# A change to a kernel

A Trainium2 kernel in raw Bass. Each change is traced through the code before it is run; then its result is given, and at the end why.

## The inputs

From the reference program:

~~~python
kernel_name = 'mk_flamingo_gated_d1_seqx_r2_1efce2'
~~~

The reference program's inputs, by name, type and shape:

~~~text
x: float32 [16, 100, 512]
ctx_1024: float32 [16, 722, 512]
g_xattn: float32 [1]
g_ffn: float32 [1]
L0_xattn_w_sim: float32 [1536]
L0_xattn_b_sim: float32 [1]
L0_xattn_W_qv: float32 [2048, 512]
L0_xattn_b_qv: float32 [512]
L0_ffn_q_w: float32 [512, 512]
L0_ffn_q_b: float32 [512]
L0_ffn_k_w: float32 [512, 256]
L0_ffn_k_b: float32 [256]
L0_ffn_v_w: float32 [512, 256]
L0_ffn_v_b: float32 [256]
L0_ffn_o_w: float32 [512, 512]
L0_ffn_o_b: float32 [512]
L0_ffn_router_w: float32 [512, 8]
L0_ffn_router_b: float32 [8]
L0_ffn_w1: float32 [8, 512, 1024]
L0_ffn_b1: float32 [8, 1024]
L0_ffn_w2: float32 [8, 1024, 512]
L0_ffn_b2: float32 [8, 512]
~~~

## The kernel

This version passes the check below. Parts that the changes do not touch are left out, as marked.

~~~python
from collections import namedtuple
from contextlib import ExitStack
import numpy as np
import concourse.bass as bass
from concourse import mybir
F32 = mybir.dt.float32
F32R = mybir.dt.float32r
U32 = mybir.dt.uint32
ALU = mybir.AluOpType
ACT = mybir.ActivationFunctionType
AX = mybir.AxisListType
P = 128
B, S, D = 16, 100, 512
C = 722
KC = D // P
JC = -(-C // P)
JREST = C - (JC - 1) * P
NF = 3 * KC
NS = 2 * KC
H, KPH = 16, 16
LAT = H * KPH
HB = P // KPH
NB = LAT // P
HD = D // H
E, FF = 8, 2 * D
FC = FF // P
EPS = 1e-5
TOP = 2
TR = 256
TW = TR // P
NT = (TOP * B * S + E * (TR - 1)) // TR
NTE = -(-B * S // TR)
W1_ORDER = (*range(0, FC, 2), *range(1, FC, 2))
LIST = B * S + TR + 64
CLEARS = 12
CLEAR_ROWS = E * LIST // P // CLEARS
Stages = namedtuple("Stages", "cur prev route place ahead")
def chunk_rows(j):
    return P if j < JC - 1 else JREST
def apart(eng, done):
    eng.wait_ge(done, 1)
def over_batches(eng, step):
    step(0, 0)
    step(1, 1)
    with eng.Fori(1, B // 2 - 1) as i:
        step(2 * i, 0)
        step(2 * i + 1, 1)
    step(B - 2, 0)
    step(B - 1, 1)
def over_tiles(eng, step):
    step(0, 0, True)
    step(1, 1, True)
    with eng.Fori(1, NT // 2 - 1) as i:
        step(2 * i, 0, True)
        step(2 * i + 1, 1, True)
    step(NT - 2, 0, True)
    step(NT - 1, 1, False)
def over_attend_steps(eng, step):
    def flags(t):
        return Stages(cur=t < B, prev=1 <= t <= B, route=2 <= t <= B + 1, place=t >= 3, ahead=t + 1 < B)
    for t in range(4):
        step(t, t % 2, flags(t))
    with eng.Fori(2, B // 2 - 1) as i:
        step(2 * i, 0, flags(4))
        step(2 * i + 1, 1, flags(4))
    for t in range(B - 2, B + 3):
        step(t, t % 2, flags(t))
def build(nc, x, ctx_1024, g_xattn, g_ffn, w_sim, b_sim, W_qv, b_qv, q_w, q_b, k_w, k_b, v_w, v_b, o_w, o_b,
          router_w, router_b, w1, b1, w2, b2, out):
    stack = ExitStack()
    with stack:
        base = -(-nc.sbuf_base // 32) * 32
        cursor = [base]
        def place(name, shape, dt=F32):
            size = int(np.prod(shape[1:])) * 4
            t = nc.alloc_sbuf_tensor_at(name, shape, dt, offset=cursor[0])
            cursor[0] += -(-size // 32) * 32
            return t
        def sem(name):
            return stack.enter_context(nc.semaphore(name))
# ... lines 81 to 109 left out
        before = place("before", [P, P])
# ... lines 111 to 116 left out
        x_row = place("x_row", [S, B, TOP])
        run = place("run", [P, E])
        out_row = place("out_row", [S, B])
        pad_row = place("pad_row", [P, 1])
        item = [place(f"item{i}", [S, TOP, 2]) for i in range(2)]
        plan_i = place("plan_i", [1, 2 * NT], U32)
        hcb = [place(f"hcb{i}", [P, KC]) for i in range(2)]
        zeros = place("zeros", [P, D])
        x_all = place("x_all", [S, B, D])
        region_a = cursor[0]
        W_hc = place("W_hc", [P, KC, D])
        W_bar = place("W_bar", [P, KC, D])
        Wh = place("Wh", [P, NS, D], F32R)
        Wl = place("Wl", [P, NS, D], F32R)
        fT = place("fT", [P, B, 2 * KC, S])
        region_s = cursor[0]
        wstage = [place(f"wstage{i}", [P, D]) for i in range(2)]
        region_b = cursor[0]
        ctx = [place(f"ctx{i}", [P, JC, D]) for i in range(2)]
        ctxT = place("ctxT", [P, KC, C])
        hc = place("hc", [S, D])
        aT = place("aT", [P, KC, S])
        prob = place("prob", [S, C])
        probT = place("probT", [P, JC, S])
        w1_b = place("w1_b", [S, D])
        junk = place("junk", [S, D])
        end = cursor[0]
        cursor[0] = region_b
        wqk = place("wqk", [P, KC, 2 * LAT])
        wv = place("wv", [P, KC, LAT])
        fh = [place(f"fh{i}", [P, NF, S], F32R) for i in range(2)]
        fl = [place(f"fl{i}", [P, NF, S], F32R) for i in range(2)]
        prod = place("prod", [P, KC, S])
        We = place("We", [P, KC, D])
        Weh = place("Weh", [P, KC, D], F32R)
        Wel = place("Wel", [P, KC, D], F32R)
        diag = place("diag", [S, S])
        scaled = place("scaled", [P, KC, S])
        b_qv_b = place("b_qv_b", [S, D])
        y_b = place("y_b", [S, D])
        end = max(end, cursor[0])
        cursor[0] = region_s
        wo = place("wo", [P, NB, D])
        cursor[0] = region_a
        hs = place("hs", [S, D])
        hsT = place("hsT", [P, KC, S])
        qT = place("qT", [P, NB, S])
        KTm = place("KTm", [P, NB, HB, S])
        V = [place(f"V{i}", [S, H, KPH + 1]) for i in range(2)]
        att = [place(f"att{i}", [S, HB, S]) for i in range(2)]
        attT = [place(f"attT{i}", [S, HB, S]) for i in range(2)]
        smax = [place(f"smax{i}", [S, HB]) for i in range(2)]
        den = place("den", [S, H])
# ... lines 170 to 217 left out
        row_i = [place(f"row_i{i}", [P, TW, 1], U32) for i in range(2)]
        end = max(end, cursor[0])
        assert end <= nc.sbuf_usable_end, (end, nc.sbuf_usable_end)
        lists = nc.dram_tensor("lists", [E * LIST, D], F32).ap()
        items = nc.dram_tensor("items", [E * LIST, 2], F32).ap()
        total = nc.dram_tensor("total", [P + B * S, D], F32).ap()
        b1_rows = nc.dram_tensor("b1_rows", [E, P, FC], F32).ap()
        bank = [stack.enter_context(nc.psum_tensor(f"bank{i}", [P, 512], F32)) for i in range(6)]
        pair = stack.enter_context(nc.psum_tensor("pair", [P, 2, 512], F32))
# ... lines 227 to 238 left out
        out_stored = sem("out_stored")
        pool_const = sem("pool_const")
        w_split = sem("w_split")
        gate_done = sem("gate_done")
        dve_step = sem("dve_step")
        mv_done = sem("mv_done")
        var_done = sem("var_done")
        rstd_done = sem("rstd_done")
        hc_ready = sem("hc_ready")
        rowsim_done = sem("rowsim_done")
        hq_half = sem("hq_half")
        hcT_ps = sem("hcT_ps")
        hcT_sb = sem("hcT_sb")
        aT_ready = sem("aT_ready")
        ctxT_ps = sem("ctxT_ps")
        ctxT_even = sem("ctxT_even")
        ctxT_odd = sem("ctxT_odd")
        sim_done = sem("sim_done")
        max_done = sem("max_done")
        exp_done = sem("exp_done")
        inv_done = sem("inv_done")
        prob_done = sem("prob_done")
        probT_ps = sem("probT_ps")
        probT_sb = sem("probT_sb")
        hq_ps = sem("hq_ps")
        hq_sb = sem("hq_sb")
        pool_a = sem("pool_a")
        pool_b = sem("pool_b")
        pool_c = sem("pool_c")
        pool_exp = sem("pool_exp")
        pool_d = sem("pool_d")
        pool_ps = sem("pool_ps")
        diag_done = sem("diag_done")
        eb_done = sem("eb_done")
# ... lines 273 to 369 left out
        N_CONSTS = 3 + E + H
        N_CROSS = 6
        NPOOL = 19
        N_ATTW = 3 * KC + 1
        @block.sync
        def _(sp):
            with nc.allow_non_contiguous_dma(reason="short vectors laid over partitions"):
                def load_x(g):
                    sp.dma_start(x_all[:, 4 * g:4 * g + 4, :], x_v[:, 4 * g:4 * g + 4, :]).then_inc(x_loaded[g], 16)
                load_x(0)
                for dst, src in ((w1_b[:, :], w_sim[0:D].partition_broadcast(S)),
# ... lines 381 to 384 left out
                                 (g_b[:, 1:2], g_ffn.partition_broadcast(P))):
                    sp.dma_start(dst, src).then_inc(cross_consts_loaded, 16)
                n = 0
                def const(dst, src):
                    nonlocal n
                    n += 1
                    sp.dma_start(dst, src).then_inc(consts_loaded, 16)
                def load_ctx(b, p):
                    full = (JC - 1) * P
                    even = JREST - JREST % 16
                    for half, done in enumerate((hq_half, hq_ps)):
# ... lines 396 to 401 left out
                        sp.dma_start(ctx[p][0:even, JC - 1, cols], ctx_1024[b, full:full + even, cols]) \
                            .then_inc(ctx_loaded[p], 16)
                        sp.dma_start(ctx[p][even:JREST, JC - 1, cols], ctx_1024[b, full + even:C, cols]) \
                            .then_inc(ctx_loaded[p], 16)
                load_ctx(0, 0)
                for g in range(1, 4):
                    load_x(g)
                load_ctx(1, 1)
                for dst, part in ((W_hc, 0), (W_bar, 3)):
                    sp.dma_start(dst[:, :, :], W_qv[part * D:(part + 1) * D, :].rearrange("(c p) n -> p c n", p=P)) \
                        .then_inc(W_hc_loaded, 16)
                const(router_wT[:, :, :], router_w.rearrange("(c p) e -> p c e", p=P))
# ... lines 414 to 437 left out
                with sp.Fori(0, CLEARS) as i:
                    sp.dma_start(cleared[:, bass.ds(i * CLEAR_ROWS, CLEAR_ROWS), :],
                                 zeros[:, :].rearrange("p (o n) -> p o n", o=1).to_broadcast([P, CLEAR_ROWS, D])) \
                        .then_inc(lists_cleared, 16)
                sp.dma_start(items.rearrange("(p r) n -> p (r n)", p=P), zeros[:, 0:2 * E * LIST // P]) \
                    .then_inc(lists_cleared, 16)
                sp.wait_ge(w_split, 2 * NS)
# ... lines 445 to 451 left out
                sp.wait_ge(base_done, B)
                sp.dma_start(total[P:P + B * S, :].rearrange("(b s) d -> s b d", b=B), x_all[:, :, :]) \
                    .then_inc(base_stored, 16)
                sp.dma_start(total[0:P, :], zeros[:, :]).then_inc(base_stored, 16)
                sp.wait_ge(plan_done, 1)
                def tile_expert(t):
                    return sp.value_load(plan_i[0:1, bass.ds(t, 1)], min_val=0, max_val=E - 1)
                def tile_row_of(t):
                    return sp.value_load(plan_i[0:1, bass.ds(NT + t, 1)], min_val=0, max_val=E * LIST - TR)
                def load_rows(row):
                    sp.dma_start(xs[:, :, :], lists[bass.ds(row, TR), :].rearrange("(w p) n -> p w n", p=P)) \
                        .then_inc(xs_loaded, 16)
                def load_items(row, p):
                    sp.dma_start(item_t[p][:, :, :], items[bass.ds(row, TR), :].rearrange("(w p) n -> p w n", p=P)) \
                        .then_inc(items_loaded[p], 16)
                def load_w1(e):
                    for a in range(2):
                        sp.dma_start(raw1[:, :, :].rearrange("p (c a) n -> p c a n", c=KC)[:, :, a, :],
                                     w1[bass.ds(e, 1)].rearrange("o (c p) n -> p (o c) n", p=P)[:, :, a * D:(a + 1) * D]) \
                            .then_inc(raw1_loaded[a], 16)
                def load_biases(e, p):
                    sp.dma_start(b1_t[p][:, :], b1_rows[bass.ds(e, 1)].rearrange("o p f -> (o p) f")) \
                        .then_inc(bias_loaded[p], 16)
                    sp.dma_start(b2_t[p][:, :], b2[bass.ds(e, 1), :].to_broadcast([P, D])).then_inc(bias_loaded[p], 16)
                def load_w2(e):
                    sp.dma_start(raw2[:, :, :], w2[bass.ds(e, 1)].rearrange("o (c p) n -> p (o c) n", p=P)) \
                        .then_inc(raw2_loaded, 16)
                e0 = tile_expert(0)
                for i in range(2):
                    sp.wait_ge(scattered[i], TOP * B * 16)
                row0 = tile_row_of(0)
                load_rows(row0)
                load_w1(e0)
                load_items(row0, 0)
                load_biases(e0, 0)
                load_w2(e0)
                def tile(t, p, more):
                    if more:
                        e = tile_expert(t + 1)
                        sp.wait_ge(xT_ps, TW * (t + 1))
                        row = tile_row_of(t + 1)
                        load_rows(row)
                        sp.wait_ge(w1l_done, (t + 1) * FC)
                        load_w1(e)
                        sp.wait_ge(y_weighted, TW * t + 2)
                        load_items(row, 1 - p)
                        load_biases(e, 1 - p)
                        sp.wait_ge(w2l_done, (t + 1) * FC + 1)
# ... lines 500 to 510 left out
        def _(pool):
            n = 0
            def own(ins):
                nonlocal n
                n += 1
                ins.then_inc(pool_const, 1)
                pool.wait_ge(pool_const, n)
# ... lines 518 to 533 left out
            own(pool.affine_select(out=before_e[:, :, :], in_=before_e[:, :, :], compare_op=ALU.is_gt, fill=0.0,
                                   base=0, pattern=[[1, E], [-1, E]], channel_multiplier=0))
            for dst, count, step in ((tile_row, NTE, TR), (list_row, E, LIST), (tile_no, NT, 1)):
                own(pool.iota(dst[:, :], pattern=[[step, count]], base=0, channel_multiplier=0,
                              allow_small_or_imprecise_dtypes=True))
            own(pool.iota(out_row[:, :], pattern=[[S, B]], base=P, channel_multiplier=1,
# ... lines 540 to 542 left out
            own(pool.memset(run[:, :], 0.0))
            own(pool.memset(zeros[:, :], 0.0))
            for k, (first, end) in enumerate(((0, 4), (4, B))):
                pool.wait_ge(var_done, k + 1)
                pool.tensor_tensor(rstd[:, first:end], var_eps[:, first:end], minus_half[0:S, first:end], ALU.pow) \
                    .then_inc(rstd_done, 1)
            with pool.Fori(0, NS // 2) as m:
# ... lines 550 to 552 left out
                for i in range(2):
                    pool.wait_ge(wstage_loaded[i], k * 8 + 16)
                    pool.tensor_copy(Wh[:, k + i, :], wstage[i][:, :]).then_inc(w_split, 1)
                    pool.wait_ge(w_split, k * 2 + 2 * i + 1)
                    pool.tensor_tensor(Wl[:, k + i, :], wstage[i][:, :], Wh[:, k + i, :].bitcast(F32), ALU.subtract) \
                        .then_inc(w_split, 1)
                pool.wait_ge(w_split, k * 2 + 4)
            pool.wait_ge(W_hc_loaded, 32)
            def effective_w(b, p):
                for c in range(KC):
                    pool.wait_ge(W_scaled, KC * b + c + 1)
                    pool.tensor_tensor(We[:, c, :], We[:, c, :], W_hc[:, c, :], ALU.add).then_inc(We_done, 1)
# ... lines 565 to 577 left out
                    pool.indirect_dma_start(items[:, :], bass.IndirectOffsetOnAxis(ap=x_row_i[TOP * (b % 2) + k][:, :], axis=0),
                                            item[b % 2][:, k, :], None).then_inc(scattered[b % 2], 16)
            pool.wait_ge(base_stored, 32)
            for t in range(NT):
                for w in range(TW):
                    pool.wait_ge(y_weighted, TW * t + w + 3)
                    if t + w > 0:
                        pool.wait_ge(added[1 - w], (t + w) * 16)
                    pool.indirect_dma_start(total[:, :], bass.IndirectOffsetOnAxis(ap=row_i[t % 2][:, w, :], axis=0),
                                            y_t[w][:, :], None, compute_op=ALU.add).then_inc(added[w], 16)
        @block.scalar
        def _(act):
            act.wait_ge(cross_consts_loaded, N_CROSS * 16)
            act.preload_act_table(ACT.Exp)
            act.activation(tg[:, :], g_b[:, :], ACT.Tanh).then_inc(gate_done, 1)
            def evac_ctxT(nb, chunks):
                for j in chunks:
                    act.wait_ge(ctxT_ps, nb * JC + j + 1)
                    r = chunk_rows(j)
                    act.activation(ctxT[:, :, j * P:j * P + r],
                                   bank[1 + j % 4][:, :].rearrange("p (c n) -> p c n", c=KC)[:, :, 0:r],
                                   ACT.Copy).then_inc(ctxT_even, 1)
            evac_ctxT(0, (0, 2, 4))
            def cross(b, p):
                last = isinstance(b, int) and b == B - 1
                apart(act, pool_const)
                act.wait_ge(max_done, b + 1)
                act.wait_ge(probT_ps, 2 * b)
                act.activation(prob[:, :].rearrange("s (u n) -> s u n", u=2), pair[0:S, :, 0:C // 2], ACT.Exp,
                               bias=nmax_all[:, bass.ds(b, 1)],
                               accum_out=psum_row[:, :]).then_inc(exp_done, 1)
                if not last:
                    evac_ctxT(b + 1, (0, 2))
                for u in range(2):
                    act.wait_ge(probT_ps, 2 * b + u + 1)
                    act.wait_ge(hq_ps, b)
                    act.activation(probT[:, 3 * u:3 * u + 2, :],
                                   pair[:, u, 0:2 * S].rearrange("p (c s) -> p c s", c=2), ACT.Copy)
                    r = chunk_rows(3 * u + 2)
                    act.activation(probT[0:r, 3 * u + 2, :], pair[0:r, u, 2 * S:3 * S], ACT.Copy) \
                        .then_inc(probT_sb, 1)
                if not last:
                    evac_ctxT(b + 1, (4,))
                else:
                    act.wait_ge(pool_c, 1)
                    act.activation(pool_e[:, :], pool_e[:, :], ACT.Exp).then_inc(pool_exp, 1)
                apart(act, pool_const)
                act.wait_ge(hq_ps, b + 1)
                act.activation(fT[:, b, KC:2 * KC, :], bank[5][:, 0:KC * S].rearrange("p (c s) -> p c s", c=KC),
                               ACT.Copy).then_inc(hq_sb, 1)
            over_batches(act, cross)
            def round_first(nb, q):
                if not (isinstance(nb, int) and nb < 2):
                    act.wait_ge(y_done, nb - 1)
                apart(act, pool_const)
                act.wait_ge(hq_sb, nb + 1)
                act.activation(fh[q][:, 0:2 * KC, :], fT[:, nb, :, :], ACT.Copy).then_inc(fh_lowhalf, 1)
            def scale_w(nb, q):
                act.wait_ge(hcb_done, nb + 1)
                if not (isinstance(nb, int) and nb == 0):
                    act.wait_ge(Wel_done, KC * nb)
                for c in range(KC):
                    act.activation(We[:, c, :], W_bar[:, c, :], ACT.Copy, scale=hcb[q][:, c:c + 1]) \
                        .then_inc(W_scaled, 1)
            def round_second(nb, q):
                act.wait_ge(prod_done, nb + 1)
                act.activation(fh[q][:, 2 * KC:NF, :], prod[:, :, :], ACT.Copy).then_inc(fh_highhalf, 1)
            act.wait_ge(pool_d, 1)
            act.wait_ge(W_hc_loaded, 32)
# ... lines 647 to 649 left out
            def project(b, p):
                if not (isinstance(b, int) and b == 0):
                    act.wait_ge(y_done, b)
                for c in range(KC):
                    act.wait_ge(We_done, KC * b + c + 1)
                    act.activation(Weh[:, c, :], We[:, c, :], ACT.Copy).then_inc(Weh_done, 1)
                if not (isinstance(b, int) and b == B - 1):
                    round_first(b + 1, 1 - p)
                    round_second(b + 1, 1 - p)
                    scale_w(b + 1, 1 - p)
            over_batches(act, project)
            def attT_to_sbuf(b, u):
                act.wait_ge(attT_ps, 2 * b + u + 1)
                act.activation(attT[u][:, :, :].rearrange("s (u h) n -> s u h n", u=2),
                               pair[0:S, :, 0:4 * S].rearrange("s u (h n) -> s u h n", h=4), ACT.Copy) \
                    .then_inc(attT_sb, 1)
            def exponentials(t, u):
                act.wait_ge(sub_done, 2 * t + u + 1)
                act.activation(att[u][:, :, :], att[u][:, :, :], ACT.Exp, scale=float(KPH) ** -0.5) \
                    .then_inc(att_exp, 1)
            def hsT_to_sbuf(b):
                act.wait_ge(hsT_ps, b + 1)
                act.activation(hsT[:, :, :], bank[4][:, 0:KC * S].rearrange("p (c s) -> p c s", c=KC), ACT.Copy) \
                    .then_inc(hsT_sb, 1)
            hsT_to_sbuf(0)
            def attend(t, p, do):
                if do.route:
                    act.wait_ge(mT_ps, t - 1)
                    act.activation(mT[:, :, :], bank[0][:, 0:KC * S].rearrange("p (c s) -> p c s", c=KC), ACT.Copy) \
                        .then_inc(mT_sb, 1)
                if do.prev:
# ... lines 681 to 689 left out
                if do.prev:
                    act.wait_ge(aoT_ps, t)
                    act.activation(aoT[:, :, :], aoT_bank.rearrange("p (g s) -> p g s", g=NB), ACT.Copy) \
                        .then_inc(aoT_sb, 1)
                if do.ahead:
# ... lines 695 to 702 left out
            def high_w1(t):
                act.wait_ge(h_ps, t * FC + 1)
                for i in W1_ORDER:
                    if i < 2:
                        act.wait_ge(raw1_loaded[i], (t + 1) * 16)
                    act.activation(w1h[:, i // 2, (i % 2) * D:(i % 2 + 1) * D], raw1[:, i, :], ACT.Copy) \
                        .then_inc(w1h_done, 1)
            def high_rows(t, p):
                act.wait_ge(xT_ps, TW * (t + 1))
                for w in range(TW):
                    act.activation(mTh[p][:, :, w * P:(w + 1) * P], bank[2 + w][:, :].rearrange("p (c n) -> p c n", c=KC),
                                   ACT.Copy).then_inc(mTh_done, 1)
            high_rows(0, 0)
            high_w1(0)
            def tile(t, p, more):
# ... lines 718 to 720 left out
                for f in range(FC):
                    act.activation(w2h[:, f, :], raw2[:, f, :], ACT.Copy).then_inc(w2h_done, 1)
                    act.wait_ge(h_ps, t * FC + f + 2)
                    act.wait_ge(h1l_done, t * FC + f + 1)
# ... lines 725 to 731 left out
        def _(pe):
            pe.wait_ge(pool_const, NPOOL)
            def pool_step(n):
                if n == 1:
                    pe.wait_ge(pool_a, 1)
                    nc.tensor.transpose(bank[0][0:B, 0:S], rmax[:, :], ident[0:S, 0:S]).then_inc(pool_ps, 1)
                elif n == 2:
                    pe.wait_ge(pool_b, 1)
                    nc.tensor.transpose(bank[0][0:S, 0:B], pool_maxb[:, :], ident[0:B, 0:B]).then_inc(pool_ps, 1)
                else:
                    pe.wait_ge(pool_exp, 1)
                    nc.tensor.matmul(bank[0][:, 0:B], ones[0:S, :], pool_e[:, :], start=True, stop=True) \
                        .then_inc(pool_ps, 1)
            def hc_transposes(nb):
                pe.wait_ge(hc_ready, nb + 1)
                pe.wait_ge(aT_ready, nb)
                for c in range(KC):
                    t = nc.tensor.transpose(bank[0][:, c * S:(c + 1) * S], hc[:, c * P:(c + 1) * P], ident[0:S, 0:S])
                t.then_inc(hcT_ps, 1)
            def ctx_transposes(nb, p, chunks):
                pe.wait_ge(ctx_loaded[p], (nb - p) * 48 + 96)
                for j in chunks:
                    r = chunk_rows(j)
                    pe.wait_ge(ctxT_odd if j % 2 else ctxT_even, nb * (JC // 2) + j // 4)
                    for c in range(KC):
                        t = nc.tensor.transpose(bank[1 + j % 4][:, c * P:c * P + r], ctx[p][0:r, j, c * P:(c + 1) * P],
                                                ident[0:r, 0:r])
                    t.then_inc(ctxT_ps, 1)
            ctx_transposes(0, 0, range(JC))
            hc_transposes(0)
            def cross(b, p):
                last = isinstance(b, int) and b == B - 1
                pe.wait_ge(aT_ready, b + 1)
                pe.wait_ge(ctxT_even, (b + 1) * (JC // 2))
                pe.wait_ge(ctxT_odd, (b + 1) * (JC // 2))
                pe.wait_ge(probT_sb, 2 * b)
                for u in range(2):
                    for c in range(KC):
                        t = nc.tensor.matmul(pair[0:S, u, 0:C // 2], aT[:, c, :], ctxT[:, c, u * (C // 2):(u + 1) * (C // 2)],
                                             start=(c == 0), stop=(c == KC - 1))
                t.then_inc(sim_done, 1)
                if not last:
                    ctx_transposes(b + 1, 1 - p, range(4))
                    hc_transposes(b + 1)
                pe.wait_ge(prob_done, b + 1)
                for u in range(2):
                    for i in range(3):
                        j = 3 * u + i
                        r = chunk_rows(j)
                        t = nc.tensor.transpose(pair[0:r, u, i * S:(i + 1) * S], prob[:, j * P:j * P + r],
                                                ident[0:S, 0:S])
                    t.then_inc(probT_ps, 1)
                if not last:
                    ctx_transposes(b + 1, 1 - p, range(4, JC))
                pe.wait_ge(probT_sb, 2 * b + 2)
                pe.wait_ge(hq_sb, b)
                for c in range(KC):
                    if last and c > 0:
                        pool_step(c)
                    for j in range(JC):
                        r = chunk_rows(j)
                        t = nc.tensor.matmul(bank[5][:, c * S:(c + 1) * S], ctx[p][0:r, j, c * P:(c + 1) * P],
                                             probT[0:r, j, :], start=(j == 0), stop=(j == JC - 1))
                    if c == KC // 2 - 1:
                        t.then_inc(hq_half, 1)
                t.then_inc(hq_ps, 1)
            over_batches(pe, cross)
            def weights_of(nb):
                pe.wait_ge(diag_done, nb + 1)
                nc.tensor.matmul(bank[2][:, 0:S], ones[0:S, :], diag[:, :], start=True, stop=True).then_inc(eb_done, 1)
            weights_of(0)
            def project(b, p):
                pe.wait_ge(w_split, 2 * NS)
                pe.wait_ge(fh_highhalf, b + 1)
                pe.wait_ge(fl_highhalf, b + 1)
                if not (isinstance(b, int) and b < 2):
                    pe.wait_ge(y_biased, b - 1)
                if not (isinstance(b, int) and b == B - 1):
                    weights_of(b + 1)
                for k in (*range(KC, NF), *range(KC)):
                    if k >= KC:
                        wh, wl = Wh[:, k - KC, :], Wl[:, k - KC, :]
                    else:
                        pe.wait_ge(Weh_done, KC * b + k + 1)
                        pe.wait_ge(Wel_done, KC * b + k + 1)
                        wh, wl = Weh[:, k, :], Wel[:, k, :]
                    nc.tensor.matmul(bank[p][0:S, :], fl[p][:, k, :], wh, start=(k == KC), stop=False)
                    nc.tensor.matmul(bank[p][0:S, :], fh[p][:, k, :], wl, start=False, stop=False)
                    t = nc.tensor.matmul(bank[p][0:S, :], fh[p][:, k, :], wh, start=False, stop=(k == KC - 1))
                t.then_inc(y_done, 1)
            over_batches(pe, project)
            def att_transposes(b, u):
                pe.wait_ge(att_exp, 2 * b + u + 1)
                if not (isinstance(b, int) and b == 0 and u == 0):
                    pe.wait_ge(attT_sb, 2 * b + u)
                for h in range(HB):
                    m = nc.tensor.transpose(pair[0:S, h // 4, (h % 4) * S:(h % 4 + 1) * S], att[u][:, h, :],
                                            ident[0:S, 0:S])
                m.then_inc(attT_ps, 1)
            def scores(t, u):
                pe.wait_ge(q_sb, t + 1)
                pe.wait_ge(k_sb, 2 * t + u + 1)
                for i in range(2):
                    m = nc.tensor.matmul(bank[2 * u + i][0:S, 0:4 * S], qT[:, u, :],
                                         KTm[:, u, 4 * i:4 * i + 4, :].rearrange("p h s -> p (h s)"),
                                         start=True, stop=True)
                m.then_inc(sc_ps, 1)
            def mix(b, p, u):
                pe.wait_ge(attT_sb, 2 * b + u + 1)
                for h in range(HB * u, HB * (u + 1)):
                    m = nc.tensor.matmul(ao_bank[:, h * (KPH + 1):(h + 1) * (KPH + 1)], attT[u][:, h % HB, :],
                                         V[p][:, h, :], start=True, stop=True)
                return m
            def hs_transposes(b):
                pe.wait_ge(hs_ready, b + 1)
                if not (isinstance(b, int) and b == 0):
                    pe.wait_ge(q_sb, b)
                    pe.wait_ge(k_sb, 2 * b)
                for c in range(KC):
                    m = nc.tensor.transpose(bank[4][:, c * S:(c + 1) * S], hs[:, c * P:(c + 1) * P], ident[0:S, 0:S])
                m.then_inc(hsT_ps, 1)
# ... lines 853 to 934 left out
            def rows_of(t):
                pe.wait_ge(xs_loaded, (t + 1) * 16)
                for w in range(TW):
                    for c in range(KC):
                        m = nc.tensor.transpose(bank[2 + w][:, c * P:(c + 1) * P], xs[:, w, c * P:(c + 1) * P],
                                                ident[:, :])
                    m.then_inc(xT_ps, 1)
            rows_of(0)
            def tile(t, p, more):
                pe.wait_ge(mTh_done, TW * (t + 1))
                pe.wait_ge(mTl_done, TW * (t + 1))
                for f in range(FC):
# ... lines 947 to 950 left out
                    for c in range(KC):
                        wh, wl = (w[:, c, f * P:(f + 1) * P] for w in (w1h, w1l))
                        nc.tensor.matmul(bank[f % 2][:, 0:TR], wl, mTh[p][:, c, :], start=(c == 0), stop=False)
                        nc.tensor.matmul(bank[f % 2][:, 0:TR], wh, mTl[p][:, c, :], start=False, stop=False)
                        m = nc.tensor.matmul(bank[f % 2][:, 0:TR], wh, mTh[p][:, c, :], start=False,
                                             stop=(c == KC - 1))
                    m.then_inc(h_ps, 1)
                if more:
                    rows_of(t + 1)
                for w in range(TW):
                    pe.wait_ge(y_sb, TW * t + w + 1)
                    for f in range(FC):
# ... lines 963 to 965 left out
                        hh, hl = (h[:, f, w * P:(w + 1) * P] for h in (h1h, h1l))
                        nc.tensor.matmul(bank[4 + w][:, :], hl, w2h[:, f, :], start=(f == 0), stop=False)
                        nc.tensor.matmul(bank[4 + w][:, :], hh, w2l[:, f, :], start=False, stop=False)
                        m = nc.tensor.matmul(bank[4 + w][:, :], hh, w2h[:, f, :], start=False, stop=(f == FC - 1))
                    m.then_inc(o_ps, 1)
            over_tiles(pe, tile)
        @block.vector
        def _(dve):
            n = 0
            def own(ins):
                nonlocal n
                n += 1
                ins.then_inc(dve_step, 1)
                dve.wait_ge(dve_step, n)
            def row_stats(first, end):
                for b in range(first, end):
                    ins = dve.bn_aggr(mv[:, b, :], stats[:, b, :])
                own(ins)
                dve.tensor_scalar(var_eps[:, first:end], mv[:, first:end, 1], EPS, None, ALU.add).then_inc(var_done, 1)
            def first_stats(first, end):
                for b in range(first, end):
                    if b % 4 == 0:
                        dve.wait_ge(x_loaded[b // 4], 16)
                    ins = dve.bn_stats(stats[:, b, :], x_all[:, b, :])
                own(ins)
                row_stats(first, end)
            first_stats(0, 4)
            dve.wait_ge(cross_consts_loaded, N_CROSS * 16)
            dve.wait_ge(rstd_done, 1)
            def normalise(dst, b, done):
                dve.tensor_scalar(dst, x_all[:, b, :], mv[:, b, 0:1], rstd[:, bass.ds(b, 1)], ALU.subtract, ALU.mult) \
                    .then_inc(done, 1)
            def next_hc(nb):
                dve.wait_ge(hcT_ps, nb)
                normalise(hc[:, :], nb, hc_ready)
                dve.wait_ge(hc_ready, nb + 1)
                dve.scalar_tensor_tensor(junk[:, :], hc[:, :], 1.0, w1_b[:, :], ALU.mult, ALU.mult,
                                         accum_out=rowsim_all[:, bass.ds(nb, 1)]).then_inc(rowsim_done, 1)
            def next_aT(nb):
                src = bank[0][:, 0:KC * S].rearrange("p (c s) -> p c s", c=KC)
                apart(dve, pool_const)
                dve.wait_ge(hcT_ps, nb + 1)
                dve.tensor_copy(fT[:, nb, 0:KC, :], src).then_inc(hcT_sb, 1)
                dve.wait_ge(sim_done, nb)
                for c in range(KC):
                    ins = dve.tensor_scalar(aT[:, c, :], src[:, c, :], w3T[:, c:c + 1], w2T[:, c:c + 1], ALU.mult,
                                            ALU.add)
                ins.then_inc(aT_ready, 1)
            def odd_ctxT(nb, chunks):
                for j in chunks:
                    dve.wait_ge(ctxT_ps, nb * JC + j + 1)
                    r = chunk_rows(j)
                    dve.tensor_copy(ctxT[:, :, j * P:j * P + r],
                                    bank[1 + j % 4][:, :].rearrange("p (c n) -> p c n", c=KC)[:, :, 0:r]) \
                        .then_inc(ctxT_odd, 1)
            next_hc(0)
            odd_ctxT(0, (1, 3, 5))
            next_aT(0)
            def cross(b, p):
                last = isinstance(b, int) and b == B - 1
                if not last:
                    next_hc(b + 1)
                apart(dve, pool_const)
                dve.wait_ge(sim_done, b + 1)
                dve.tensor_reduce(nmax_all[:, bass.ds(b, 1)], pair[0:S, :, 0:C // 2], axis=AX.XY, op=ALU.max,
                                  negate=True).then_inc(max_done, 1)
                if not last:
                    odd_ctxT(b + 1, (1,))
                dve.wait_ge(exp_done, b + 1)
                dve.reciprocal(prob_inv[:, :], psum_row[:, :]).then_inc(inv_done, 1)
                dve.wait_ge(inv_done, b + 1)
                dve.tensor_scalar(prob[:, :], prob[:, :], prob_inv[:, :], None, ALU.mult).then_inc(prob_done, 1)
                if not last:
                    next_aT(b + 1)
                    odd_ctxT(b + 1, (3, 5))
                if isinstance(b, int) and b == 0:
                    first_stats(4, B)
                    dve.wait_ge(rstd_done, 2)
            over_batches(dve, cross)
            own(dve.tensor_tensor(rmax[:, :], rowsim_all[:, :], nmax_all[:, :], ALU.subtract))
            dve.tensor_scalar(rmax[:, :], rmax[:, :], b_sim_b[0:S, :], None, ALU.add).then_inc(pool_a, 1)
            dve.wait_ge(pool_ps, 1)
            own(dve.tensor_reduce(pool_max[:, :], bank[0][0:B, 0:S], axis=AX.X, op=ALU.max))
            dve.tensor_copy(pool_maxb[:, :], pool_max[:, :].to_broadcast([B, S])).then_inc(pool_b, 1)
            dve.wait_ge(pool_ps, 2)
            dve.tensor_tensor(pool_e[:, :], rmax[:, :], bank[0][0:S, 0:B], ALU.subtract).then_inc(pool_c, 1)
            dve.wait_ge(pool_ps, 3)
            own(dve.reciprocal(pool_w[:, :], bank[0][0:S, 0:B]))
            dve.tensor_tensor(pool_w[:, :], pool_w[:, :], pool_e[:, :], ALU.mult).then_inc(pool_d, 1)
            dve.wait_ge(pool_d, 1)
            def diag_of(nb):
                dve.wait_ge(eb_done, nb)
                dve.tensor_scalar(diag[:, :], ident[0:S, 0:S], pool_w[:, bass.ds(nb, 1)], None, ALU.mult) \
                    .then_inc(diag_done, 1)
            def mean_row(nb, q):
                dve.wait_ge(eb_done, nb + 1)
                dve.tensor_tensor(scaled[:, :, :], fT[:, nb, 0:KC, :], bank[2][:, 0:S].rearrange("p (o s) -> p o s", o=1)
                                  .to_broadcast([P, KC, S]), ALU.mult).then_inc(scaled_done, 1)
                dve.wait_ge(scaled_done, nb + 1)
                dve.tensor_reduce(hcb[q][:, :], scaled[:, :, :], axis=AX.X, op=ALU.add).then_inc(hcb_done, 1)
            def product(nb):
                dve.wait_ge(fh_highhalf, nb)
                dve.wait_ge(fl_highhalf, nb)
                dve.tensor_tensor(prod[:, :, :], fT[:, nb, 0:KC, :], fT[:, nb, KC:2 * KC, :], ALU.mult) \
                    .then_inc(prod_done, 1)
            def low_features(nb, q):
                dve.wait_ge(fh_lowhalf, nb + 1)
                dve.tensor_tensor(fl[q][:, 0:2 * KC, :], fT[:, nb, :, :], fh[q][:, 0:2 * KC, :].bitcast(F32),
                                  ALU.subtract).then_inc(fl_lowhalf, 1)
                dve.wait_ge(fh_highhalf, nb + 1)
                dve.tensor_tensor(fl[q][:, 2 * KC:NF, :], prod[:, :, :], fh[q][:, 2 * KC:NF, :].bitcast(F32),
                                  ALU.subtract).then_inc(fl_highhalf, 1)
            diag_of(0)
            mean_row(0, 0)
# ... lines 1080 to 1085 left out
            def next_hs(t):
                if not (isinstance(t, int) and t == 0):
                    dve.wait_ge(hsT_ps, t)
                normalise(hs[:, :], t, hs_ready)
                dve.wait_ge(hs_ready, t + 1)
                dve.scalar_tensor_tensor(x_all[:, t, :], hs[:, :], tg[0:S, 1:2], x_all[:, t, :], ALU.mult, ALU.add) \
                    .then_inc(base_done, 1)
            def residual(b, p):
                dve.wait_ge(y_done, b + 1)
                dve.tensor_tensor(y_b[:, :], bank[p][0:S, :], b_qv_b[:, :], ALU.add).then_inc(y_biased, 1)
                dve.wait_ge(y_biased, b + 1)
                dve.scalar_tensor_tensor(x_all[:, b, :], y_b[:, :], tg[0:S, 0:1], x_all[:, b, :], ALU.mult, ALU.add) \
                    .then_inc(x1_done, 1)
                apart(dve, pool_const)
                dve.wait_ge(x1_done, b + 1)
                dve.bn_stats(stats[:, b, :], x_all[:, b, :]).then_inc(stats2_done, 1)
            def project(b, p):
                if not (isinstance(b, int) and b == B - 1):
                    product(b + 1)
                    mean_row(b + 1, 1 - p)
# ... lines 1106 to 1189 left out
            def route(b):
# ... lines 1191 to 1198 left out
                dve.wait_ge(probs_done, b + 1)
                dve.max(top_p[:, :], probs[:, :]).then_inc(top_done, 1)
                apart(dve, pool_const)
                dve.wait_ge(top_done, b + 1)
# ... lines 1203 to 1250 left out
            def per(a, shape):
                return a.rearrange("p (e o) -> p e o", o=1).to_broadcast(shape)
            def each(a, shape):
                return a.rearrange("p (o e) -> p o e", o=1).to_broadcast(shape)
# ... lines 1255 to 1284 left out
            def low_w1(t, n):
                i = W1_ORDER[n]
                dve.wait_ge(w1h_done, t * FC + n + 1)
                part = (i // 2, slice((i % 2) * D, (i % 2 + 1) * D))
                dve.tensor_tensor(w1l[:, part[0], part[1]], raw1[:, i, :], w1h[:, part[0], part[1]].bitcast(F32),
                                  ALU.subtract).then_inc(w1l_done, 1)
            def low_rows(t, p):
                for w in range(TW):
                    cols = slice(w * P, (w + 1) * P)
                    dve.wait_ge(mTh_done, TW * t + w + 1)
                    dve.tensor_tensor(mTl[p][:, :, cols], bank[2 + w][:, :].rearrange("p (c n) -> p c n", c=KC),
                                      mTh[p][:, :, cols].bitcast(F32), ALU.subtract).then_inc(mTl_done, 1)
            def rows_of_sum(t, p):
                dve.wait_ge(items_loaded[p], (t - p) * 8 + 16)
                dve.tensor_tensor(row_f[:, :], item_t[p][:, :, 1], pad_row[:, :].to_broadcast([P, TW]), ALU.max) \
                    .then_inc(row_max_done, 1)
                dve.wait_ge(row_max_done, t + 1)
                dve.tensor_copy(row_i[p][:, :, :].rearrange("p w o -> p (w o)"), row_f[:, :]).then_inc(row_ready, 1)
            def output(t, p, w):
                dve.wait_ge(o_ps, TW * t + w + 2)
                dve.wait_ge(bias_loaded[p], (t - p) * 16 + 32)
                if not (isinstance(t, int) and t == 0):
                    dve.wait_ge(added[w], t * 16)
                dve.tensor_tensor(y_t[w][:, :], bank[4 + w][:, :], b2_t[p][:, :], ALU.add).then_inc(y_sb, 1)
                dve.wait_ge(row_ready, t + 1)
                dve.wait_ge(y_sb, TW * t + w + 3)
                dve.tensor_scalar(y_t[w][:, :], y_t[w][:, :], item_t[p][:, w, 0:1], None, ALU.mult) \
                    .then_inc(y_weighted, 1)
# ... lines 1313 to 1334 left out
_FFN = ["q_w", "q_b", "k_w", "k_b", "v_w", "v_b", "o_w", "o_b", "router_w", "router_b", "w1", "b1", "w2", "b2"]
_INS = ["x", "ctx_1024", "g_xattn", "g_ffn"] + ["L0_xattn_" + n for n in ("w_sim", "b_sim", "W_qv", "b_qv")] \
    + ["L0_ffn_" + n for n in _FFN]
_OUTS = [((B, S, D), "float32")]
def kernel(**inputs):
# ... lines 1340 to 1345 left out
    for name in _INS:
        a = _np.ascontiguousarray(inputs[name])
        arrays[f"in_{name}_dram"] = a
        args.append(nc.dram_tensor(f"in_{name}_dram", a.shape, _mybir.dt.from_np(a.dtype), kind="ExternalInput").ap())
    for i, (shape, dtype) in enumerate(_OUTS):
        dt = _mybir.dt.from_np(_np.dtype(dtype))
        args.append(nc.dram_tensor(f"out_{i}_dram", shape, dt, kind="ExternalOutput").ap())
# ... lines 1353 to 1356 left out
~~~

## The check

Each version is built for the chip and then run in the instruction-level simulator with its race detector on. The run must end, and the outputs must be finite and agree with the reference within bounds. A version can fail by a data race, a semaphore race, a deadlock, NaN or inf, wrong values, a read of memory that it has not written, or a refusal by the build. The simulator fills memory that was never written with NaN and refuses most reads of bytes that still belong to an earlier tile.

## Change 1, to the kernel above

~~~diff
--- before.py
+++ after.py
@@ -133,9 +133,12 @@
         wstage = [place(f"wstage{i}", [P, D]) for i in range(2)]
         region_b = cursor[0]
         ctx = [place(f"ctx{i}", [P, JC, D]) for i in range(2)]
-        ctxT = place("ctxT", [P, KC, C])
+        ctxTh = place("ctxTh", [P, KC, C + 2], F32R)
+        ctxTl = place("ctxTl", [P, KC, C + 2], F32R)
         hc = place("hc", [S, D])
         aT = place("aT", [P, KC, S])
+        aTh = place("aTh", [P, KC, S], F32R)
+        aTl = place("aTl", [P, KC, S], F32R)
         prob = place("prob", [S, C])
         probT = place("probT", [P, JC, S])
         w1_b = place("w1_b", [S, D])
@@ -251,8 +254,10 @@
         hcT_sb = sem("hcT_sb")
         aT_ready = sem("aT_ready")
         ctxT_ps = sem("ctxT_ps")
-        ctxT_even = sem("ctxT_even")
-        ctxT_odd = sem("ctxT_odd")
+        ctxTh_done = sem("ctxTh_done")
+        ctxTl_done = sem("ctxTl_done")
+        aTh_done = sem("aTh_done")
+        aTl_done = sem("aTl_done")
         sim_done = sem("sim_done")
         max_done = sem("max_done")
         exp_done = sem("exp_done")
@@ -464,8 +469,8 @@
                 def load_items(row, p):
                     sp.dma_start(item_t[p][:, :, :], items[bass.ds(row, TR), :].rearrange("(w p) n -> p w n", p=P)) \
                         .then_inc(items_loaded[p], 16)
-                def load_w1(e):
-                    for a in range(2):
+                def load_w1(e, halves=(0, 1)):
+                    for a in halves:
                         sp.dma_start(raw1[:, :, :].rearrange("p (c a) n -> p c a n", c=KC)[:, :, a, :],
                                      w1[bass.ds(e, 1)].rearrange("o (c p) n -> p (o c) n", p=P)[:, :, a * D:(a + 1) * D]) \
                             .then_inc(raw1_loaded[a], 16)
@@ -477,11 +482,12 @@
                     sp.dma_start(raw2[:, :, :], w2[bass.ds(e, 1)].rearrange("o (c p) n -> p (o c) n", p=P)) \
                         .then_inc(raw2_loaded, 16)
                 e0 = tile_expert(0)
+                load_w1(e0, (0,))
+                row0 = tile_row_of(0)
                 for i in range(2):
                     sp.wait_ge(scattered[i], TOP * B * 16)
-                row0 = tile_row_of(0)
                 load_rows(row0)
-                load_w1(e0)
+                load_w1(e0, (1,))
                 load_items(row0, 0)
                 load_biases(e0, 0)
                 load_w2(e0)
@@ -590,16 +596,22 @@
             act.wait_ge(cross_consts_loaded, N_CROSS * 16)
             act.preload_act_table(ACT.Exp)
             act.activation(tg[:, :], g_b[:, :], ACT.Tanh).then_inc(gate_done, 1)
-            def evac_ctxT(nb, chunks):
+            def high_ctxT(nb, chunks):
                 for j in chunks:
                     act.wait_ge(ctxT_ps, nb * JC + j + 1)
                     r = chunk_rows(j)
-                    act.activation(ctxT[:, :, j * P:j * P + r],
+                    act.activation(ctxTh[:, :, j * P:j * P + r],
                                    bank[1 + j % 4][:, :].rearrange("p (c n) -> p c n", c=KC)[:, :, 0:r],
-                                   ACT.Copy).then_inc(ctxT_even, 1)
-            evac_ctxT(0, (0, 2, 4))
+                                   ACT.Copy).then_inc(ctxTh_done, 1)
+            def high_aT(nb):
+                act.wait_ge(aT_ready, nb + 1)
+                act.activation(aTh[:, :, :], aT[:, :, :], ACT.Copy).then_inc(aTh_done, 1)
+            high_ctxT(0, range(JC))
+            high_aT(0)
             def cross(b, p):
                 last = isinstance(b, int) and b == B - 1
+                if not last:
+                    high_ctxT(b + 1, (0,))
                 apart(act, pool_const)
                 act.wait_ge(max_done, b + 1)
                 act.wait_ge(probT_ps, 2 * b)
@@ -607,7 +619,7 @@
                                bias=nmax_all[:, bass.ds(b, 1)],
                                accum_out=psum_row[:, :]).then_inc(exp_done, 1)
                 if not last:
-                    evac_ctxT(b + 1, (0, 2))
+                    high_ctxT(b + 1, (1, 2, 3))
                 for u in range(2):
                     act.wait_ge(probT_ps, 2 * b + u + 1)
                     act.wait_ge(hq_ps, b)
@@ -617,7 +629,8 @@
                     act.activation(probT[0:r, 3 * u + 2, :], pair[0:r, u, 2 * S:3 * S], ACT.Copy) \
                         .then_inc(probT_sb, 1)
                 if not last:
-                    evac_ctxT(b + 1, (4,))
+                    high_ctxT(b + 1, (4, 5))
+                    high_aT(b + 1)
                 else:
                     act.wait_ge(pool_c, 1)
                     act.activation(pool_e[:, :], pool_e[:, :], ACT.Exp).then_inc(pool_exp, 1)
@@ -752,7 +765,8 @@
                 pe.wait_ge(ctx_loaded[p], (nb - p) * 48 + 96)
                 for j in chunks:
                     r = chunk_rows(j)
-                    pe.wait_ge(ctxT_odd if j % 2 else ctxT_even, nb * (JC // 2) + j // 4)
+                    if j >= 4 or not isinstance(nb, int) or nb > 0:
+                        pe.wait_ge(ctxTl_done, nb * JC + max(j - 3, 0))
                     for c in range(KC):
                         t = nc.tensor.transpose(bank[1 + j % 4][:, c * P:c * P + r], ctx[p][0:r, j, c * P:(c + 1) * P],
                                                 ident[0:r, 0:r])
@@ -761,14 +775,16 @@
             hc_transposes(0)
             def cross(b, p):
                 last = isinstance(b, int) and b == B - 1
-                pe.wait_ge(aT_ready, b + 1)
-                pe.wait_ge(ctxT_even, (b + 1) * (JC // 2))
-                pe.wait_ge(ctxT_odd, (b + 1) * (JC // 2))
+                pe.wait_ge(aTl_done, b + 1)
+                pe.wait_ge(ctxTl_done, (b + 1) * JC)
                 pe.wait_ge(probT_sb, 2 * b)
                 for u in range(2):
                     for c in range(KC):
-                        t = nc.tensor.matmul(pair[0:S, u, 0:C // 2], aT[:, c, :], ctxT[:, c, u * (C // 2):(u + 1) * (C // 2)],
-                                             start=(c == 0), stop=(c == KC - 1))
+                        dst = pair[0:S, u, 0:C // 2 + 1]
+                        high, low = (w[:, c, u * (C // 2):(u + 1) * (C // 2) + 1] for w in (ctxTh, ctxTl))
+                        nc.tensor.matmul(dst, aTl[:, c, :], high, start=(c == 0), stop=False)
+                        nc.tensor.matmul(dst, aTh[:, c, :], low, start=False, stop=False)
+                        t = nc.tensor.matmul(dst, aTh[:, c, :], high, start=False, stop=(c == KC - 1))
                 t.then_inc(sim_done, 1)
                 if not last:
                     ctx_transposes(b + 1, 1 - p, range(4))
@@ -1011,16 +1027,23 @@
                     ins = dve.tensor_scalar(aT[:, c, :], src[:, c, :], w3T[:, c:c + 1], w2T[:, c:c + 1], ALU.mult,
                                             ALU.add)
                 ins.then_inc(aT_ready, 1)
-            def odd_ctxT(nb, chunks):
+            def low_ctxT(nb, chunks):
                 for j in chunks:
-                    dve.wait_ge(ctxT_ps, nb * JC + j + 1)
+                    dve.wait_ge(ctxTh_done, nb * JC + j + 1)
                     r = chunk_rows(j)
-                    dve.tensor_copy(ctxT[:, :, j * P:j * P + r],
-                                    bank[1 + j % 4][:, :].rearrange("p (c n) -> p c n", c=KC)[:, :, 0:r]) \
-                        .then_inc(ctxT_odd, 1)
+                    dve.tensor_tensor(ctxTl[:, :, j * P:j * P + r],
+                                      bank[1 + j % 4][:, :].rearrange("p (c n) -> p c n", c=KC)[:, :, 0:r],
+                                      ctxTh[:, :, j * P:j * P + r].bitcast(F32), ALU.subtract).then_inc(ctxTl_done, 1)
+            def low_aT(nb):
+                dve.wait_ge(aTh_done, nb + 1)
+                dve.tensor_tensor(aTl[:, :, :], aT[:, :, :], aTh[:, :, :].bitcast(F32), ALU.subtract) \
+                    .then_inc(aTl_done, 1)
+            for dst in (ctxTh, ctxTl):
+                own(dve.tensor_copy(dst[:, :, C:C + 2], zeros[:, 0:2 * KC].rearrange("p (c n) -> p c n", c=KC)))
             next_hc(0)
-            odd_ctxT(0, (1, 3, 5))
+            low_ctxT(0, range(JC))
             next_aT(0)
+            low_aT(0)
             def cross(b, p):
                 last = isinstance(b, int) and b == B - 1
                 if not last:
@@ -1030,14 +1053,16 @@
                 dve.tensor_reduce(nmax_all[:, bass.ds(b, 1)], pair[0:S, :, 0:C // 2], axis=AX.XY, op=ALU.max,
                                   negate=True).then_inc(max_done, 1)
                 if not last:
-                    odd_ctxT(b + 1, (1,))
+                    low_ctxT(b + 1, (0,))
                 dve.wait_ge(exp_done, b + 1)
                 dve.reciprocal(prob_inv[:, :], psum_row[:, :]).then_inc(inv_done, 1)
                 dve.wait_ge(inv_done, b + 1)
                 dve.tensor_scalar(prob[:, :], prob[:, :], prob_inv[:, :], None, ALU.mult).then_inc(prob_done, 1)
                 if not last:
+                    low_ctxT(b + 1, (1,))
                     next_aT(b + 1)
-                    odd_ctxT(b + 1, (3, 5))
+                    low_ctxT(b + 1, range(2, JC))
+                    low_aT(b + 1)
                 if isinstance(b, int) and b == 0:
                     first_stats(4, B)
                     dve.wait_ge(rstd_done, 2)
~~~

### Trace

1. The diff, in order.
- Placement: `ctxT` becomes `ctxTh` and `ctxTl`, each `[P, KC, C + 2]` F32R; `aTh` and `aTl` `[P, KC, S]` are added.
- Semaphores: `ctxT_even`/`ctxT_odd` go; `ctxTh_done`, `ctxTl_done`, `aTh_done`, `aTl_done` arrive.
- SP: `load_w1` takes `halves`; the first half of expert `e0` is issued before the `scattered` waits, the second after `load_rows`.
- ACT: `high_ctxT` for all chunks, `high_aT`; chunk 0 of b+1 precedes the exponential.
- PE: the bank-reuse wait changes; the similarity becomes three F32R matmuls 362 columns wide.
- DVE: `low_ctxT`, `low_aT`, and two pad copies from `zeros`.

2. Space, and what the shift overlays. From `region_b` the first group is: ctx 2*12288 = 24576; `ctxTh` 4*724*4 = 11584, ending 36160; `ctxTl` ending 47744; `hc` 49792; `aT` 51392; `aTh` 52992; `aTl` 54592; `prob` (2888 padded to 2912) 57504; `probT` 59904; `w1_b` 61952; `junk` 64000. The second group: `wqk` 8192, `wv` 12288, `fh` 21888, `fl` 31488, `prod` 33088, `We` 41280, `Weh` 49472, `Wel` 57664, `diag` 58080, `scaled` 59680, `b_qv_b` 61728, `y_b` 63776. The old `end` already covered 63776, so the maximum rises by at most 224 bytes. From `x_all` on, the first group ends at 137216 + 64000 = 201216 bytes; `zeros` adds 2048. Against about 208 KiB that leaves about 9,600 for the small tensors, some of them in unseen lines. A refusal for space would need the old kernel to sit within 224 bytes of the limit.

3. Does the longer first group newly meet an early load? The old group ended at 64000 - 14816 = 49184. `b_qv_b` at 59680..61728 was clear of it and now lies over the last 224 bytes of `probT` and over most of `w1_b`. If its DMA were issued during the cross phase, that would be a race. Its load is in left-out lines; the six `cross_consts_loaded` transfers are `w1_b`, `g_b[:, 1:2]` and four unseen ones. This stays an open risk, not a finding. The other second-group buffers with printed writers (`fh`, `fl`, `prod`, `We`, `Weh`, `diag`, `scaled`, `y_b`) are written after the cross loops: for instance `diag_of(0)` follows `pool_d`, which depends on PE's last batch. The omitted setup of ACT after `pool_d` is likewise behind it.

4. Pad columns. `own(dve.tensor_copy(dst[:, :, C:C + 2], zeros[:, 0:2 * KC]...))` reads 8 zeros as 4 by 2. Who orders it after the Pool memset? Pool does `own(pool.memset(zeros...))`, waits on its completion, and later increments `rstd_done`; DVE has passed `dve.wait_ge(rstd_done, 1)`. The writes finish under `own`, before any `ctxTl_done` increment, and PE waits for those. `high` for u=0 is 0:362, for u=1 is 361:723. Column 722 is pad, zero; column 723 is never read.

5. Operands of the matmul. Stationary `[128, 100]`, moving `[128, 362]`, both F32R and both written as F32R by ACT or DVE. Output 362 fp32 = 1448 bytes, inside one 2 KiB bank. Column 361 of the output is extra; the maximum and the exponential read `0:C // 2`, so it is dropped. The moving start for u=1 is byte 1444 in the row, a multiple of 4, which satisfies the element alignment rule of the Trainium skill's SBUF page. The start flag falls only on c=0's first matmul per bank; the u=0 and u=1 groups are in different banks of `pair`.

6. First batch. PE: j=0..3 with `nb` = 0 have no wait; j=4 waits `ctxTl_done` 1 and writes bank 1; j=5 waits 2 and writes bank 2. ACT raises `ctxTh_done` to 1 after chunk 0, DVE subtracts from the same bank and raises `ctxTl_done` to 1. ACT and DVE thus never share a bank at once, and PE rewrites only after DVE, which follows ACT. Then `hc_transposes(0)`, `next_aT(0)` raising `aT_ready` to 1, `high_aT(0)` to `aTh_done` 1, `low_aT(0)` to `aTl_done` 1. PE's waits of `aTl_done` 1 and `ctxTl_done` 6 are met.

7. Does early `high_ctxT(b + 1, (0,))` overwrite `ctxTh` under the similarity of b? At b=0 ACT waits `ctxT_ps` 7. PE's seventh increment comes from a transpose issued after the similarity matmuls. The Trainium skill's TensorE page states that matmuls start and complete in program order, and a transpose is a matmul. The reads are over. DVE's `ctxTl` write waits `ctxTh_done` 7, behind that and behind `sim_done`. At b=5 the numbers are 37 and 37: same shape.

8. Can the new order deadlock in batch b=0?
- PE: similarity; transposes 0..3 of batch 1 wait `ctxTl_done` 6, already met; `hc_transposes(1)` needs `hc_ready` 2, issued by DVE first in its step.
- ACT: high chunk 0 (`ctxTh_done` 7), exp after `max_done` 1, high 1,2,3 (10).
- DVE: maximum, low chunk 0 (7), exp, prob, low chunk 1 (8), `next_aT(1)`.
- PE: probability transposes, then j=4 waits 7 and j=5 waits 8, both given before DVE needs anything from chunks 4 and 5.
- ACT: copies `probT`, high 4,5 (12), `high_aT(1)` waits `aT_ready` 2, given before DVE's low 2..5.
- DVE: low to 12, `low_aT(1)` waits `aTh_done` 2.
No cycle. At b=15 `last` skips all of it on every engine; `ctxTl_done` ends at 96, which PE waited for in its last step.

9. `aT` reuse. DVE rewrites `aT` for nb after `sim_done` nb; that similarity waited `aTl_done` nb, which followed `aTh_done` nb. So ACT's and DVE's reads of `aT` and PE's reads of `aTh`/`aTl` are all finished. `low_aT` reads `aT` in the same engine, ordered through `aT_ready` and `aTh_done`.

10. Stale waits and semaphores. No printed use of `ctxT`, `ctxT_even` or `ctxT_odd` remains. Each new semaphore has one incrementing engine, in order. The added `own` calls shift `dve_step` by two; the helper counts with `n`, and both calls are outside loops.

11. Early `load_w1(e0, (0,))`. `raw1_loaded[0]` still reaches 16 for tile 0 and `raw1_loaded[1]` likewise, matching `(t + 1) * 16`. It is behind `plan_done`, but no longer behind `scattered`. Does `raw1` lie over a source of the last scatters, or of a buffer still in use? `item` is placed ahead of `x_all`, outside. The row source of the other scatter, and `raw1` itself, are placed in left-out lines; the printed code cannot settle it. `row0` moving earlier reads only `plan_i`, covered by `plan_done`.

12. Weighing. Every printed wait closes. The riskiest printed access is ACT's write of `ctxTh` chunk 0 before the exponential, closed by `act.wait_ge(ctxT_ps, nb * JC + j + 1)` with TensorE's in-order completion. The three-product split keeps near-fp32 accuracy. Two unseen overlaps remain, `b_qv_b` over `w1_b`, and `raw1` over scatter sources; either would be a data race. The forecast is a pass, with a data race as the main alternative.

Verdict before the run: it passes the check (chance of passing: 69 in 100).

### Result

The version failed with a data race.

~~~text
RaceCondition: Single-core race (core 0)
WRITE(diag_125) without proper synchronization with prior op READ(probT_112) which is PE instruction #1310, but this WRITE is only synchronized with PE instructions through #1309.
Prior Instruction I-3011 :  PE Matmult out=[dt.float32@bank5_set+300:[[512, 128], [1, 100]]] in=[dt.float32@probT_112_set:[[600, 128], [1, 100]], dt.float32@ctx1_104_set+384:[[3072, 128], [1, 128]]] start_tensor_calc=True stop_tensor_calc=False tile_size=(128, 128) tile_position=(0, 0) 
Current Instruction I-5781 : DVE TensorScalarPtr wait:S[eb_done]>=0 out=[dt.float32@diag_125_set:[[100, 100], [1, 100]]] in=[dt.float32@ident_49_set:[[128, 100], [1, 100]], dt.float32@pool_w_70_set:[[16, 100], [1, 1]]] op0=AluOpType.mult reverse0=False op1=AluOpType.bypass reverse1=False apply_transpose=False is_tensor_scalar_addr=False is_scalar_tensor_tensor=False is_tensor_tensor_scan=False negate_second_output=False  update:S[diag_done]++1
~~~

## Trying a fix

The message sets DVE's write of `diag` in `diag_of(0)` (wait `eb_done` 0) against PE #1310, the j=0 matmul of c=3, which reads `probT`. In the last batch `pool_step(3)` stands before the c=3 matmuls. Its `pool_ps` 3 lets DVE compute `pool_w`, raise `pool_d` and write `diag`, knowing PE only through #1309. The enlarged `ctxTh`/`ctxTl` and added `aTh`/`aTl` move `probT` to 57504..59904 from `region_b`, over `diag` at 57664..58080; the old first group ended at 49184. DVE must wait until PE's last batch ends: `hq_ps` B, raised by its final matmul. Waiting before `diag_of(0)` costs no space. `scaled` follows `eb_done` 1, issued behind those matmuls, and ACT has already waited for `hq_ps` B, so neither needs an edit.

~~~diff
--- before.py
+++ after.py
@@ -1101,4 +1101,5 @@
                 dve.tensor_tensor(fl[q][:, 2 * KC:NF, :], prod[:, :, :], fh[q][:, 2 * KC:NF, :].bitcast(F32),
                                   ALU.subtract).then_inc(fl_highhalf, 1)
+            dve.wait_ge(hq_ps, B)
             diag_of(0)
             mean_row(0, 0)
~~~

`hq_ps` reaches B = 16 at PE's last c=3 matmul, so every `probT` read precedes the `diag` write. PE needs nothing from DVE beyond `pool_c` to get there, so no cycle arises, and space is unchanged. The unseen `b_qv_b` load over `w1_b` and the early `raw1` load ahead of the `scattered` waits could still hide a second race; the former would probably have shown during the cross phase already. A pass is more likely. Chance of passing: 77 in 100.

The patched version passed the check.

The pass confirms that waiting for `hq_ps` B cures the race without changing the split or the early `load_w1`; the patched version was not run on a chip. The check also raised nothing at the two overlaps that the forecast left open, which rest on left-out lines. Given up is the overlap of the first `diag` write with the c=3 matmuls. Issuing `pool_step(3)` behind those matmuls would be another place to mend.

## Why change 1 failed

The deciding rule, in message and code, is that a wait covers only instructions up to the increment, not those the same engine issues behind it. Before the change, distance in memory was the protection: the whole first group ended below `diag`, so no order was needed. A chip could be harmed: the Trainium skill's architecture overview calls unsynced concurrent access a real hazard. No run here shows corrupted values.

The trace in hindsight. Step 3 went wrong. It said the second-group buffers "are written after the cross loops: for instance `diag_of(0)` follows `pool_d`, which depends on PE's last batch". That holds for DVE's own program order, but `pool_d` depends on only part of PE's last batch. Step 2's sums already held the ends of both buffers, yet step 3 compared only `b_qv_b` with the first group.

Step 12 repeated the omission by counting only two open overlaps. For those two, `b_qv_b` and `raw1`, the patched version keeps the early `load_w1` and still lays `b_qv_b` over the end of `probT` and most of `w1_b`; the check raised neither there.

To carry over. When a change grows one of two buffer groups laid over the same region, compare every newly overlapping pair, and check that the waits before the later write place it, directly or through other engines, after the last access of the old tenant, read or write.
